# A change to a kernel

A Trainium2 kernel in raw Bass. Each change is traced through the code before it is run; then its result is given, and at the end why.

## The inputs

From the reference program:

~~~python
kernel_name = 'mk_dlrm_tower_d1_rec_r8_269da2'
~~~

The reference program's inputs, by name, type and shape:

~~~text
dense_ctx: float32 [512, 16]
ids: int32 [512, 39]
tbl_0: float32 [12500, 16]
tbl_1: float32 [125000, 16]
tbl_2: float32 [125000, 16]
tbl_3: float32 [125000, 16]
tbl_4: float32 [1250, 16]
tbl_5: float32 [12500, 16]
tbl_6: float32 [12500, 16]
tbl_7: float32 [12500, 16]
tbl_8: float32 [1250, 16]
tbl_9: float32 [125000, 16]
tbl_10: float32 [1000, 16]
tbl_11: float32 [1250, 16]
tbl_12: float32 [1250, 16]
tbl_13: float32 [12500, 16]
tbl_14: float32 [12500, 16]
tbl_15: float32 [1250, 16]
tbl_16: float32 [12500, 16]
tbl_17: float32 [1000, 16]
tbl_18: float32 [1000, 16]
tbl_19: float32 [125000, 16]
tbl_20: float32 [1250, 16]
tbl_21: float32 [12500, 16]
tbl_22: float32 [12500, 16]
tbl_23: float32 [12500, 16]
tbl_24: float32 [1250, 16]
tbl_25: float32 [12500, 16]
tbl_26: float32 [1000, 16]
tbl_27: float32 [1000, 16]
tbl_28: float32 [1000, 16]
tbl_29: float32 [12500, 16]
tbl_30: float32 [1000, 16]
tbl_31: float32 [1250, 16]
tbl_32: float32 [1250, 16]
tbl_33: float32 [125000, 16]
tbl_34: float32 [1000, 16]
tbl_35: float32 [1000, 16]
tbl_36: float32 [1250, 16]
tbl_37: float32 [125000, 16]
tbl_38: float32 [1250, 16]
W_top1: float32 [400, 512]
b_top1: float32 [512]
W_top2: float32 [512, 256]
b_top2: float32 [256]
W_top3: float32 [256, 1]
L0_rec_f0: float32 [1521, 128]
L0_rec_f1: float32 [4992, 128]
L0_rec_f2: float32 [4992, 128]
~~~

## The kernel

This version passes the check below. Parts that the changes do not touch are left out, as marked.

~~~python
from contextlib import ExitStack
import concourse.bass as bass
from concourse import mybir
F32 = mybir.dt.float32
F32R = mybir.dt.float32r
I32 = mybir.dt.int32
ALU = mybir.AluOpType
ACT = mybir.ActivationFunctionType
AX_X = mybir.AxisListType.X
P = 128
NF = 39
D = 16
M = 128
NB = 512
NCHUNK = NB // P
GROUPS = 4
TILES = 4
BT = P // D
BG = BT * TILES
COLS = BG * D
TPC = GROUPS * TILES
NK = NF // 2 + 1
KB = 3
NPROD = -(-NK // KB)
PAIRS = NK * NF
ZB = -(-PAIRS // P)
REST = PAIRS - P * (ZB - 1)
R_HH, R_LH, R_HL = 0, 32, 64
XW = NF + NK - 1
FB = 4
KIND = "ADADADADAD"
NBANK = len(KIND)
SLOTS = TILES * NBANK
WIDTH = [min(FB, NF - FB * j) for j in range(NBANK)]
YB = 4
STT = sum(w for w, k in zip(WIDTH, KIND) if k == "D")
MUL = sum(w for w, k in zip(WIDTH, KIND) if k == "A")
NA = KIND.count("A")
ADDS = NA - 1
STEP = 3
def prod0(q):
    return 7 if q == GROUPS - 1 else 3
def trans0(q):
    return prod0(q) + STEP + 2
L1_LAG = 4
def cur_slot(q):
    return trans0(q) + STEP * (ZB - 1) + L1_LAG + 1
GRAM = 9
GATHER_TILES = 11
H1, H2 = 512, 256
N1, N2 = H1 // P, H2 // P
ND = 16
def stt_count(tile, j):
    return tile * STT + sum(w for w, k in zip(WIDTH[:j + 1], KIND) if k == "D")
def mul_count(tile, j):
    return tile * MUL + sum(w for w, k in zip(WIDTH[:j + 1], KIND) if k == "A")
def krows(k):
    return min(P, PAIRS - P * k)
def build(nc, dense_ctx, ids, tables, w_top1, b_top1, w_top2, b_top2, w_top3, f0, f1, f2,
          identity, sample_mask, out):
    with ExitStack() as ctx:
        def sb(name, shape, dt=F32):
            return ctx.enter_context(nc.sbuf_tensor(name, shape, dt))
        def psum(name, shape):
            return ctx.enter_context(nc.psum_tensor(name, shape, F32))
        def sem(name):
            return ctx.enter_context(nc.semaphore(name))
        ident = sb("ident", [P, P])
        mask = sb("mask", [P, BT])
        ids_sb = sb("ids_sb", [P, NF], I32)
        xg = sb("xg", [P, NF, D])
        xt = sb("xt", [NF, P * D])
        xs = sb("xs", [P, GROUPS, TILES, XW])
        xhl = sb("xhl", [P, GROUPS, TILES, 2, NF + 1], F32R)
# ... lines 75 to 81 left out
        w1_hi = sb("w1_hi", [P, NF * M], F32R)
        w1_lo = sb("w1_lo", [P, NF * M], F32R)
# ... lines 84 to 86 left out
        scaled = sb("scaled", [P, 2, NA, FB * M])
        wa, wb, ws = (scaled[:].rearrange("p u a m -> p (u a m)")[:, i * ZB * M:(i + 1) * ZB * M]
                      .rearrange("p (k m) -> p k m", m=M) for i in range(3))
        pair = sb("pair", [P, 2, FB * M])
        psumg = sb("psumg", [P, 2, FB * M])
        part = sb("part", [P, 2, 4, M])
        half = sb("half", [P, 2, 2, M])
        cur2 = sb("cur2", [P, 2, M])
        cur2_hi = sb("cur2_hi", [P, 2, M], F32R)
        cur2_lo = sb("cur2_lo", [P, 2, M], F32R)
        xd = sb("xd", [P, 2, 2, BT, NF + 1], F32R)
        gs = sb("gs", [P, NF + 1, P])
        w1 = gs[:, 0:NF, :].rearrange("p f m -> p (f m)")
        z1 = sb("z1", [P, P])
# ... lines 101 to 103 left out
        wt1 = sb("wt1", [P, 3, H1])
        wt1d = sb("wt1d", [ND, H1])
        wt2 = sb("wt2", [P, N1, H2])
        wt3 = sb("wt3", [P, N2])
        b1 = sb("b1", [P, N1])
        b2 = sb("b2", [P, N2])
        dn = sb("dn", [P, NCHUNK, ND])
# ... lines 111 to 113 left out
        ysb = sb("ysb", [1, NB])
# ... lines 115 to 117 left out
        m_ps = psum("m_ps", [P, COLS])
        ident_in = sem("ident_in")
        pairs_in = sem("pairs_in")
        pairs_zero = sem("pairs_zero")
        w1_in = sem("w1_in")
        w2_in = sem("w2_in")
        top_in = sem("top_in")
        dense_in = sem("dense_in")
        ids_in = sem("ids_in")
        gathered = sem("gathered")
# ... lines 128 to 131 left out
        w1_high = sem("w1_high")
        w1_low = sem("w1_low")
# ... lines 134 to 146 left out
        mul_done = sem("mul_done")
        add_done = sem("add_done")
        half_done = sem("half_done")
        pair_done = sem("pair_done")
        cur2_ready = sem("cur2_ready")
        cur2_high = sem("cur2_high")
        cur2_low = sem("cur2_low")
        x_low = sem("x_low")
        xd_ready = sem("xd_ready")
        gram_ready = sem("gram_ready")
        gram_out = sem("gram_out")
        z2_kept = sem("z2_kept")
        tail_ready = sem("tail_ready")
        tail_out = sem("tail_out")
        y_out = sem("y_out")
        def wait(eng, s, n):
            if not isinstance(n, int) or n > 0:
                eng.wait_ge(s, n)
        def turn1_count(chunk, piece):
            return chunk * 8 + 1 + piece + 1
        def turn2_count(chunk, q):
            return chunk * 8 + 5 + q + 1
        ids_rows = ids.rearrange("(c p) f -> c p f", p=P)
        out_rows = out.rearrange("(c b) o -> c (o b)", b=P)
        def pair_loads():
            def run(to, k, lo, hi, first):
                while lo < hi:
# ... lines 174 to 184 left out
        pair_list = list(pair_loads())
        block = ctx.enter_context(nc.Block())
        @block.sync
        def _(sp):
            def load_ids(chunk):
                sp.dma_start(ids_sb[:], ids_rows[chunk]).then_inc(ids_in, 16)
            def send(chunk):
                sp.wait_ge(tail_out, 4 * chunk + 4)
                sp.dma_start(out_rows[chunk:chunk + 1], ysb[:, chunk * P:(chunk + 1) * P]).then_inc(y_out, 16)
            load_ids(0)
            sp.dma_start(ident[:], identity).then_inc(ident_in, 16)
            sp.dma_start(mask[:], sample_mask).then_inc(ident_in, 16)
            sp.dma_start(gs[:, 0:NF, :],
                         f1.rearrange("(f g) m -> g f m", g=P)).then_inc(w1_in, 16)
            sp.wait_ge(pairs_zero, 1)
            for to, of in pair_list[0::2]:
                sp.dma_start(to, of).then_inc(pairs_in, 16)
            sp.dma_start(w2[:], f2.rearrange("(f g) m -> g f m", g=P)).then_inc(w2_in, 16)
            sp.wait_ge(gathered, 16 * NF)
            load_ids(1)
            for c in range(2, NCHUNK):
                sp.wait_ge(gathered, 16 * NF * c)
                load_ids(c)
                send(c - 2)
            send(NCHUNK - 2)
            send(NCHUNK - 1)
            sp.wait_ge(y_out, 16 * NCHUNK)
        @block.gpsimd
        def _(pool):
            def gather(feats):
                for f in feats:
                    nc.gpsimd.indirect_dma_start(
                        xg[:, f, :], None, tables[f],
                        bass.IndirectOffsetOnAxis(ap=ids_sb[:, f:f + 1], axis=0)).then_inc(gathered, 16)
            nc.gpsimd.memset(wb, 0.0).then_inc(pairs_zero, 1)
            nc.gpsimd.memset(xhl[:, :, :, 0, NF:].bitcast(F32), 1.0)
            nc.gpsimd.memset(xhl[:, :, :, 1, NF:].bitcast(F32), 0.0)
            nc.gpsimd.memset(z_rest[:].bitcast(F32), 0.0)
            nc.gpsimd.memset(wr[:].bitcast(F32), 0.0).then_inc(zeros_set, 1)
            pool.wait_ge(ids_in, 16)
            gather(range(NF))
            pool.wait_ge(ident_in, 32)
            def chunk(c, first=False, last=False):
                for q in range(GROUPS):
                    for t in range(TILES):
                        tile = c * TPC + q * TILES + t
                        u = t % 2
                        if t == 0:
                            pool.wait_ge(x_low, c * GROUPS + q + 1)
                        wait(pool, gram_ready, tile - 1)
                        nc.gpsimd.tensor_tensor(
                            xd[:, u, :, :, :],
                            mask[:].unsqueeze(1).unsqueeze(3).to_broadcast([P, 2, BT, NF + 1]),
                            xhl[:, q, t, :, :].bitcast(F32).unsqueeze(2).to_broadcast([P, 2, BT, NF + 1]),
                            ALU.mult).then_inc(xd_ready, 1)
                        for a in range(2, NA):
                            pool.wait_ge(mul_done, tile * MUL + FB * (a + 1))
                            wait(pool, add_done, tile * ADDS + a - 2)
                            if a == 2:
                                pool.wait_ge(pair_done, tile + 1)
                            prev = pair[:, u, :] if a == 2 else psumg[:, (a - 1) % 2, :]
                            nc.gpsimd.tensor_tensor(psumg[:, a % 2, :], prev, scaled[:, u, a, :],
                                                    ALU.add).then_inc(add_done, 1)
                        pool.wait_ge(add_done, tile * ADDS + ADDS - 1)
                        wait(pool, cur2_ready, tile - 1)
                        if q == 0 and t == 0 and not last:
                            pool.wait_ge(ids_in, 16 * (c + 2))
                            pool.wait_ge(turned, turn1_count(c, 3))
                        g = psumg[:, (NA - 1) % 2, :].rearrange("p (h m) -> p h m", m=2 * M)
                        nc.gpsimd.tensor_tensor(
                            part[:, u, 2:4, :].rearrange("p h m -> p (h m)"),
                            g[:, 0, :], g[:, 1, :], ALU.add).then_inc(add_done, 1)
                        n = q * TILES + t
                        if n < GATHER_TILES and not last:
                            gather(range(NF * n // GATHER_TILES, NF * (n + 1) // GATHER_TILES))
            chunk(0, first=True)
            with pool.Fori(1, NCHUNK - 1) as c:
                chunk(c)
            chunk(NCHUNK - 1, last=True)
        @block.scalar
        def _(act):
            def turned_dense():
                act.wait_ge(turned, 1)
                nc.scalar.copy(dnt[:], t_ps[0:ND, 0, :]).then_inc(turned_out, 1)
            def turn1_out(chunk, piece, bank):
                act.wait_ge(turned, turn1_count(chunk, piece))
                to = xt[:].rearrange("f (b d) -> f d b", d=D)[:, 4 * piece:4 * piece + 4, :]
                nc.scalar.copy(to, t_ps[0:NF, bank, :].rearrange("f (d b) -> f d b", b=P)
                               ).then_inc(turned_out, 1)
            def turn2_out(chunk, q, bank):
                act.wait_ge(turned, turn2_count(chunk, q))
                of = t_ps[:, bank, 0:TILES * NF].rearrange("p (t f) -> p t f", f=NF)
                nc.scalar.copy(xs[:, q, :, 0:NF], of)
                nc.scalar.copy(xs[:, q, :, NF:XW], of[:, :, 0:XW - NF])
                nc.scalar.copy(xhl[:, q, :, 0, 0:NF], of).then_inc(turned_out, 1)
            def z_high_out(g, k, bank):
                act.wait_ge(z_turned, g * ZB + k + 1)
                wait(act, l1_step, g * ZB + k - 2 if 3 <= k < ZB - 1 else g * ZB)
                of = t_ps[0:krows(k), bank, :]
                if k < ZB - 1:
                    nc.scalar.copy(z_hi[:, k % 3, :], of).then_inc(z_high, 1)
                else:
                    nc.scalar.copy(z_rest[R_LH:R_LH + REST, :], of)
                    nc.scalar.copy(z_rest[R_HH:R_HH + REST, :], of).then_inc(z_high, 1)
            def c_high_out(g, u):
                act.wait_ge(l1_step, (g + 1) * ZB)
                nc.scalar.copy(c_hi[:, u, :], c_ps[:]).then_inc(c_high, 1)
            def cur2_high_out(tile, u):
                act.wait_ge(cur2_ready, tile + 1)
                wait(act, gram_ready, tile - 1)
                nc.scalar.copy(cur2_hi[:, u, :], cur2[:, u, :]).then_inc(cur2_high, 1)
            def keep_z1(c):
                act.wait_ge(z1_sum, GROUPS * (c + 1))
                nc.scalar.copy(z1m[:], z1[:]).then_inc(z1_kept, 1)
            def gram_read(tile, b0):
                act.wait_ge(gram_ready, tile + 1)
                nc.scalar.copy(gs[:, :, b0:b0 + BT],
                               m_ps[:, 0:BT * (NF + 1)].rearrange("p (b f) -> p f b", f=NF + 1)
                               ).then_inc(gram_out, 1)
# ... lines 304 to 321 left out
            def y_read(c):
                act.wait_ge(tail_ready, 4 * c + 4)
                nc.scalar.copy(ysb[:, bass.ds(c * P, P)], m_ps[0:1, 0:P]).then_inc(tail_out, 1)
            def multiply(tile, q, t, j):
                a = KIND[:j].count("A")
                act.wait_ge(y_ready, tile * NBANK + j + 1)
                if a < 2:
                    wait(act, pair_done, tile - 1)
                else:
                    wait(act, add_done, (tile - 2) * ADDS + a - 1)
                for i in range(FB):
                    f = FB * j + i
                    nc.scalar.activation(
                        scaled[:, t % 2, a, i * M:(i + 1) * M],
                        y_ps[:, (t * NBANK + j) % YB, i * M:(i + 1) * M], ACT.Copy,
                        scale=xs[:, q, t, f:f + 1]).then_inc(mul_done, 1)
            for to, of in pair_list[1::2]:
                if to is pair_list[1][0]:
                    act.wait_ge(pairs_zero, 1)
                act.dma_start(to, of).then_inc(pairs_in, 16)
            act.dma_start(dn[:], dense_ctx.rearrange("(c p) n -> p c n", p=P)).then_inc(dense_in, 16)
            act.dma_start(wt1[:], w_top1[0:3 * M, :].rearrange("(k p) n -> p k n", p=P)).then_inc(top_in, 16)
            act.dma_start(wt1d[:], w_top1[3 * M:3 * M + ND, :]).then_inc(top_in, 16)
            act.dma_start(wt2[:], w_top2.rearrange("(k p) n -> p k n", p=P)).then_inc(top_in, 16)
            act.dma_start(wt3[:], w_top3).then_inc(top_in, 16)
            act.dma_start(b1[:], b_top1).then_inc(top_in, 16)
            act.dma_start(b2[:], b_top2).then_inc(top_in, 16)
            act.wait_ge(w1_in, 16)
            nc.scalar.copy(w1_hi[:], w1).then_inc(w1_high, 1)
            act.wait_ge(ws_sum, 1)
# ... lines 352 to 354 left out
            for row in (R_HH, R_HL):
                last = nc.scalar.copy(wr[row:row + REST, :], ws[0:REST, ZB - 1, :])
            last.then_inc(ws_high, 1)
            turned_dense()
            for piece in range(4):
                turn1_out(0, piece, (1 + piece) % 2)
            turn2_out(0, 0, 5 % 2)
            for k in range(ZB):
                z_high_out(0, k, (6 + k) % 2)
            c_high_out(0, 0)
            act.wait_ge(top_in, 96)
            act.wait_ge(ident_in, 32)
            def chunk(c, first=False, last=False):
                bank = 13
                for q in range(GROUPS):
                    prep = not (last and q == GROUPS - 1)
                    g1 = c * GROUPS + q + 1
                    for s in range(SLOTS):
                        t, j = divmod(s, NBANK)
                        tile = c * TPC + q * TILES + t
                        if q == GROUPS - 1 and s == 0:
                            keep_z1(c)
                        if KIND[j] == "A":
                            multiply(tile, q, t, j)
                        if j == 0 and not (first and q == 0 and t < 2):
                            gram_read(tile - 2, (q * BG + (t - 2) * BT) % P)
                        if prep:
                            if q < 3 and s == 1:
                                turn2_out(c, q + 1, bank % 2)
                                bank += 1
                            if q == 3 and 1 <= s <= 4:
                                turn1_out(c + 1, s - 1, bank % 2)
                                bank += 1
                            if q == 3 and s == 6:
                                turn2_out(c + 1, 0, bank % 2)
                                bank += 1
                            k, r = divmod(s - trans0(q) - 1, STEP)
                            if r == 0 and 0 <= k < ZB:
                                z_high_out(g1, k, bank % 2)
                                bank += 1
                            if s == cur_slot(q):
                                c_high_out(g1, (q + 1) % 2)
                        if j == 6 and not (first and q == 0 and t == 0):
                            cur2_high_out(tile - 1, (t + 1) % 2)
                        if not first:
                            if q == 0 and s == NBANK:
                                keep_z2(c - 1)
                            if q == 0 and s == 18:
                                z3_out(c - 1)
                            if q == 0 and s == 26:
                                h1_out(c - 1)
                            if q == 0 and s == 35:
                                h2_out(c - 1)
                            if q == 1 and s == 3:
                                y_read(c - 1)
            chunk(0, first=True)
            with act.Fori(1, NCHUNK - 1) as c:
                chunk(c)
            c = NCHUNK - 1
# ... lines 414 to 419 left out
            h1_out(c)
            h2_out(c)
            y_read(c)
        @block.vector
        def _(dve):
            def products(g, k, q):
                if k == 0:
                    dve.wait_ge(turned_out, turn2_count(*q))
                    nc.vector.tensor_tensor(xhl[:, q[1], :, 1, 0:NF], xs[:, q[1], :, 0:NF],
                                            xhl[:, q[1], :, 0, 0:NF].bitcast(F32),
                                            ALU.subtract).then_inc(x_low, 1)
                    wait(dve, z_turned, g * ZB)
                nk = min(KB, NK - KB * k)
                w = xs[:, q[1], :, KB * k:KB * k + nk + NF - 1]
                ahead = bass.AP(tensor=w.tensor, offset=w.offset,
                                ap=[w.ap[0], w.ap[1], [1, nk], [1, NF]])
                of = xs[:, q[1], :, 0:NF].unsqueeze(2).to_broadcast([P, TILES, nk, NF])
                to = zp[:, :, KB * NF * k:KB * NF * k + nk * NF].rearrange("p t (k f) -> p t k f", f=NF)
                nc.vector.tensor_tensor(to, of, ahead, ALU.mult).then_inc(multiplied, 1)
            def z_low_out(g, k, bank):
                dve.wait_ge(z_high, g * ZB + k + 1)
                r = krows(k)
                high, low = z_hi[:, k % 3, :], z_lo[:, k % 3, :]
                if k == ZB - 1:
                    high, low = z_rest[R_HH:R_HH + REST, :], z_rest[R_HL:R_HL + REST, :]
                nc.vector.tensor_tensor(low, t_ps[0:r, bank, :], high.bitcast(F32),
                                        ALU.subtract).then_inc(z_low, 1)
            def c_low_out(g, u):
                dve.wait_ge(c_high, g + 1)
                nc.vector.tensor_tensor(c_lo[:, u, :], c_ps[:], c_hi[:, u, :].bitcast(F32),
                                        ALU.subtract).then_inc(c_low, 1)
            def z1_out(g, q, kept):
                dve.wait_ge(l1_step, (g + 1) * ZB)
                wait(dve, z1_kept, kept)
                nc.vector.tensor_reduce(z1[:, q * BG:(q + 1) * BG],
                                        c_ps[:].rearrange("m (b d) -> m b d", d=D), AX_X,
                                        ALU.add).then_inc(z1_sum, 1)
# ... lines 457 to 478 left out
                wait(dve, gram_ready, tile - 1)
                nc.vector.tensor_tensor(cur2[:, u, :], half[:, u, 0, :], half[:, u, 1, :],
                                        ALU.add).then_inc(cur2_ready, 1)
            def add_pair(tile, u):
                dve.wait_ge(mul_done, tile * MUL + 2 * FB)
                wait(dve, add_done, (tile - 2) * ADDS + 1)
                nc.vector.tensor_tensor(pair[:, u, :], scaled[:, u, 0, :], scaled[:, u, 1, :],
                                        ALU.add).then_inc(pair_done, 1)
            def cur2_low_out(tile, u):
                dve.wait_ge(cur2_high, tile + 1)
                nc.vector.tensor_tensor(cur2_lo[:, u, :], cur2[:, u, :], cur2_hi[:, u, :].bitcast(F32),
                                        ALU.subtract).then_inc(cur2_low, 1)
            dve.wait_ge(pairs_in, 16 * len(pair_list))
            for k in range(ZB):
                last = nc.vector.tensor_tensor(ws[0:krows(k), k, :], wa[0:krows(k), k, :],
                                               wb[0:krows(k), k, :], ALU.add)
# ... lines 495 to 498 left out
                                        ALU.subtract)
            nc.vector.tensor_tensor(wr[R_LH:R_LH + REST, :], ws[0:REST, ZB - 1, :],
                                    wr[R_HH:R_HH + REST, :].bitcast(F32), ALU.subtract).then_inc(ws_low, 1)
            dve.wait_ge(w1_high, 1)
            nc.vector.tensor_tensor(w1_lo[:], w1, w1_hi[:].bitcast(F32), ALU.subtract).then_inc(w1_low, 1)
            for k in range(NPROD):
                products(0, k, (0, 0))
            for k in range(ZB):
                z_low_out(0, k, (6 + k) % 2)
            c_low_out(0, 0)
            z1_out(0, 0, 0)
            def chunk(c, first=False, last=False):
                bank = 13
                for q in range(GROUPS):
                    prep = not (last and q == GROUPS - 1)
                    g1 = c * GROUPS + q + 1
                    nxt = (c, q + 1) if q < 3 else (c + 1, 0)
                    if prep:
                        bank += 5 if q == 3 else 1
                    for s in range(SLOTS):
                        t, j = divmod(s, NBANK)
                        tile = c * TPC + q * TILES + t
                        if KIND[j] == "D":
                            accumulate(tile, q, t, j)
                        if prep:
                            k, r = divmod(s - prod0(q), STEP)
                            if r == 0 and 0 <= k < NPROD:
                                products(g1, k, nxt)
                            k, r = divmod(s - trans0(q) - 2, STEP)
                            if r == 0 and 0 <= k < ZB:
                                z_low_out(g1, k, bank % 2)
                                bank += 1
                            if s == cur_slot(q) + 1:
                                c_low_out(g1, (q + 1) % 2)
                            if s == cur_slot(q) + 2:
                                z1_out(g1, nxt[1], c + 1 if q == 3 else (c if not first else 0))
                        if j == 3 and not (first and q == 0 and t == 0):
                            finish(tile - 1, (t + 1) % 2)
                        if j == 4:
                            add_pair(tile, t % 2)
                        if j == 6 and not (first and q == 0 and t == 0):
                            cur2_low_out(tile - 1, (t + 1) % 2)
            chunk(0, first=True)
            with dve.Fori(1, NCHUNK - 1) as c:
# ... lines 543 to 547 left out
        def _(pe):
# ... lines 549 to 551 left out
                wait(pe, z_low, g * ZB + k + 1)
            def turn_dense():
                pe.wait_ge(dense_in, 16)
                pe.wait_ge(ident_in, 32)
                for c in range(NCHUNK):
                    last = nc.tensor.transpose(t_ps[0:ND, 0, c * P:(c + 1) * P], dn[:, c, :], ident[:])
                last.then_inc(turned, 1)
            def turn1_waits(chunk, piece, g):
                if piece == 0:
                    pe.wait_ge(gathered, 16 * NF * (chunk + 1))
                if piece < 2:
                    bank_free(g, piece - 2)
                else:
                    pe.wait_ge(turned_out, turn1_count(chunk, piece - 2))
            def turn2_waits(chunk, q, g):
                pe.wait_ge(turned_out, turn1_count(chunk, 3))
                bank_free(g, -2)
            def turn1(piece, bank):
                for i in range(4):
                    d = 4 * piece + i
                    last = nc.tensor.transpose(t_ps[0:NF, bank, i * P:(i + 1) * P], xg[:, :, d], ident[:])
                last.then_inc(turned, 1)
            def turn2(q, bank):
                for t in range(TILES):
                    a = (q * TILES + t) * P
                    last = nc.tensor.transpose(t_ps[:, bank, t * NF:(t + 1) * NF], xt[:, a:a + P],
                                               ident[0:NF, 0:NF])
                last.then_inc(turned, 1)
# ... lines 580 to 621 left out
                nc.tensor.matmul(to, hi, w1_lo[:, w], start=False, stop=False)
                others()
                nc.tensor.matmul(to, lo, w1_hi[:, w], start=False, stop=True).then_inc(y_ready, 1)
            def gram(tile, u, tails):
                wait(pe, gram_out, tile)
                if tails is not None:
                    pe.wait_ge(tail_out, tails)
                pe.wait_ge(xd_ready, tile + 1)
                pe.wait_ge(cur2_high, tile + 1)
                to = m_ps[:, 0:BT * (NF + 1)]
                x_hi, x_lo = (xd[:, u, i, :, :].rearrange("p b f -> p (b f)") for i in range(2))
                nc.tensor.matmul(to, cur2_hi[:, u, :], x_hi, start=True, stop=False)
                nc.tensor.matmul(to, cur2_hi[:, u, :], x_lo, start=False, stop=False)
                pe.wait_ge(cur2_low, tile + 1)
                nc.tensor.matmul(to, cur2_lo[:, u, :], x_hi, start=False, stop=True
                                 ).then_inc(gram_ready, 1)
            def layer3(c, lo, hi):
                if lo == 0:
                    pe.wait_ge(gram_out, TPC * (c + 1))
                for f in range(lo, min(hi, NF)):
                    last = nc.tensor.matmul(m_ps[:, 0:P], w2[:, f, :], gs[:, f, :], start=(f == 0),
                                            stop=(f == NF - 1))
                if hi >= NF:
                    last.then_inc(tail_ready, 1)
# ... lines 646 to 697 left out
            def chunk(c, first=False, last=False):
                bank = 13
                for q in range(GROUPS):
                    prep = not (last and q == GROUPS - 1)
                    g1 = c * GROUPS + q + 1
                    for s in range(SLOTS):
                        t, j = divmod(s, NBANK)
                        tile = c * TPC + q * TILES + t
                        def others():
                            if prep and q < 3 and s == 0:
                                turn2_waits(c, q + 1, g1)
                            if prep and q == 3 and s < 4:
                                turn1_waits(c + 1, s, g1)
                            if prep and q == 3 and s == 5:
                                turn2_waits(c + 1, 0, g1)
                        layer2(tile, q, t, j, g1, others)
                        if prep:
                            if q < 3 and s == 0:
                                turn2(q + 1, bank % 2)
                                bank += 1
                            if q == 3 and s < 4:
                                turn1(s, bank % 2)
                                bank += 1
                            if q == 3 and s == 5:
                                turn2(0, bank % 2)
                                bank += 1
                            k, r = divmod(s - trans0(q), STEP)
                            if r == 0 and 0 <= k < ZB:
                                def after():
                                    if k >= 2:
                                        bank_free(g1, k - 2)
                                    elif q == 3:
                                        pe.wait_ge(turned_out, turn2_count(c + 1, 0))
                                    else:
                                        pe.wait_ge(turned_out, turn2_count(c, q + 1))
                                        bank_free(g1, -1)
                                z_turn(g1, k, bank % 2, after)
                                bank += 1
                            k, r = divmod(s - trans0(q) - L1_LAG, STEP)
                            if r == 0 and 0 <= k < ZB:
                                layer1(g1, k)
                        if j == GRAM and not (first and q == 0 and t == 0):
                            between = not first and 1 <= q * TILES + t <= 4
                            gram(tile - 1, (t + 1) % 2, 4 * (c - 1) + q * TILES + t if between else None)
                        if not first:
                            if q == 0 and 11 <= s <= 17:
                                layer3(c - 1, 6 * (s - 11), 6 * (s - 10))
                            if q == 0 and 21 <= s < 21 + N1:
                                tower1(c - 1, TPC * c + 1, s - 21)
                            if q == 0 and 32 <= s < 32 + N2:
                                tower2(c - 1, TPC * c + 2, s - 32)
                            if q == 1 and s == 1:
                                tower3(c - 1, TPC * c + 3)
# ... lines 751 to 753 left out
            c = NCHUNK - 1
            chunk(c, last=True)
            n = NCHUNK * TPC
            gram(n - 1, 1, None)
            layer3(c, 0, NF)
            for i in range(N1):
                tower1(c, n, i)
# ... lines 761 to 763 left out
def kernel(**inputs):
# ... lines 765 to 770 left out
    def given(name, a):
        a = _np.ascontiguousarray(a)
        arrays[f"in_{name}_dram"] = a
        return nc.dram_tensor(f"in_{name}_dram", a.shape, _mybir.dt.from_np(a.dtype), kind="ExternalInput").ap()
    identity = _np.eye(P, dtype=_np.float32)
    sample_mask = _np.repeat(_np.eye(BT, dtype=_np.float32), D, axis=0)
    args = [given(n, inputs[n]) for n in ("dense_ctx", "ids")]
    args.append([given(f"tbl_{f}", inputs[f"tbl_{f}"]) for f in range(NF)])
    args += [given("W_top1", inputs["W_top1"]),
             given("b_top1", _np.asarray(inputs["b_top1"]).reshape(N1, P).T),
             given("W_top2", inputs["W_top2"]),
             given("b_top2", _np.asarray(inputs["b_top2"]).reshape(N2, P).T),
             given("W_top3", _np.asarray(inputs["W_top3"]).reshape(N2, P).T)]
    args += [given(n, inputs[n]) for n in ("L0_rec_f0", "L0_rec_f1", "L0_rec_f2")]
    args += [given("identity", identity), given("sample_mask", sample_mask)]
    out = nc.dram_tensor("out_0_dram", (NB, 1), _mybir.dt.float32, kind="ExternalOutput").ap()
    build(nc, *args, out)
    r = _run(nc, [arrays], core_ids=[0])
    return r.results[0]["out_0_dram"]
~~~

## The check

Each version is built for the chip and then run in the instruction-level simulator with its race detector on. The run must end, and the outputs must be finite and agree with the reference within bounds. A version can fail by a data race, a semaphore race, a deadlock, NaN or inf, wrong values, a read of memory that it has not written, or a refusal by the build. The simulator fills memory that was never written with NaN and refuses most reads of bytes that still belong to an earlier tile.

## Change 1, to the kernel above

~~~diff
--- before.py
+++ after.py
@@ -19,6 +19,7 @@
 BG = BT * TILES
 COLS = BG * D
 TPC = GROUPS * TILES
+HALF = TILES // 2
 NK = NF // 2 + 1
 KB = 3
 NPROD = -(-NK // KB)
@@ -36,15 +37,30 @@
 STT = sum(w for w, k in zip(WIDTH, KIND) if k == "D")
 MUL = sum(w for w, k in zip(WIDTH, KIND) if k == "A")
 NA = KIND.count("A")
-ADDS = NA - 1
+ADDS = NA
 STEP = 3
+PROD_Q = 3
+PROD_Q3 = 7
+TRANS_LAG = 4
+HIGH_LAG = 0
+LOW_LAG = 1
+T1 = 1
+T1_READ = 0
+T2_SLOT = 5
+T2_READ = 0
+CUR_LAG = 0
+CLOW_LAG = 0
+FIN = 3
+CH = 6
+CL = 6
+GR = 0
 def prod0(q):
-    return 7 if q == GROUPS - 1 else 3
+    return PROD_Q3 if q == GROUPS - 1 else PROD_Q
 def trans0(q):
-    return prod0(q) + STEP + 2
-L1_LAG = 4
+    return prod0(q) + STEP + TRANS_LAG
+L1_LAG = 5
 def cur_slot(q):
-    return trans0(q) + STEP * (ZB - 1) + L1_LAG + 1
+    return trans0(q) + STEP * (ZB - 1) + L1_LAG + CUR_LAG
 GRAM = 9
 GATHER_TILES = 11
 H1, H2 = 512, 256
@@ -57,7 +73,7 @@
 def krows(k):
     return min(P, PAIRS - P * k)
 def build(nc, dense_ctx, ids, tables, w_top1, b_top1, w_top2, b_top2, w_top3, f0, f1, f2,
-          identity, sample_mask, out):
+          identity, out):
     with ExitStack() as ctx:
         def sb(name, shape, dt=F32):
             return ctx.enter_context(nc.sbuf_tensor(name, shape, dt))
@@ -66,7 +82,6 @@
         def sem(name):
             return ctx.enter_context(nc.semaphore(name))
         ident = sb("ident", [P, P])
-        mask = sb("mask", [P, BT])
         ids_sb = sb("ids_sb", [P, NF], I32)
         xg = sb("xg", [P, NF, D])
         xt = sb("xt", [NF, P * D])
@@ -87,14 +102,13 @@
         scaled = sb("scaled", [P, 2, NA, FB * M])
         wa, wb, ws = (scaled[:].rearrange("p u a m -> p (u a m)")[:, i * ZB * M:(i + 1) * ZB * M]
                       .rearrange("p (k m) -> p k m", m=M) for i in range(3))
-        pair = sb("pair", [P, 2, FB * M])
         psumg = sb("psumg", [P, 2, FB * M])
         part = sb("part", [P, 2, 4, M])
         half = sb("half", [P, 2, 2, M])
         cur2 = sb("cur2", [P, 2, M])
         cur2_hi = sb("cur2_hi", [P, 2, M], F32R)
         cur2_lo = sb("cur2_lo", [P, 2, M], F32R)
-        xd = sb("xd", [P, 2, 2, BT, NF + 1], F32R)
+        xd = sb("xd", [P, 2, HALF, BT, 2, NF + 1], F32R)
         gs = sb("gs", [P, NF + 1, P])
         w1 = gs[:, 0:NF, :].rearrange("p f m -> p (f m)")
         z1 = sb("z1", [P, P])
@@ -147,12 +161,12 @@
         mul_done = sem("mul_done")
         add_done = sem("add_done")
         half_done = sem("half_done")
-        pair_done = sem("pair_done")
         cur2_ready = sem("cur2_ready")
         cur2_high = sem("cur2_high")
         cur2_low = sem("cur2_low")
         x_low = sem("x_low")
-        xd_ready = sem("xd_ready")
+        xd_zero = sem("xd_zero")
+        xd_ready = [sem("xd_first"), sem("xd_second")]
         gram_ready = sem("gram_ready")
         gram_out = sem("gram_out")
         z2_kept = sem("z2_kept")
@@ -166,8 +180,7 @@
             return chunk * 8 + 1 + piece + 1
         def turn2_count(chunk, q):
             return chunk * 8 + 5 + q + 1
-        ids_rows = ids.rearrange("(c p) f -> c p f", p=P)
-        out_rows = out.rearrange("(c b) o -> c (o b)", b=P)
+        out_rows = out.rearrange("b o -> o b")
         def pair_loads():
             def run(to, k, lo, hi, first):
                 while lo < hi:
@@ -186,28 +199,37 @@
         block = ctx.enter_context(nc.Block())
         @block.sync
         def _(sp):
-            def load_ids(chunk):
-                sp.dma_start(ids_sb[:], ids_rows[chunk]).then_inc(ids_in, 16)
-            def send(chunk):
-                sp.wait_ge(tail_out, 4 * chunk + 4)
-                sp.dma_start(out_rows[chunk:chunk + 1], ysb[:, chunk * P:(chunk + 1) * P]).then_inc(y_out, 16)
-            load_ids(0)
+            def spread(c, h):
+                q, t = divmod(h * HALF, TILES)
+                if isinstance(c, int) and c == 0 and h < 2:
+                    sp.wait_ge(x_low, 1)
+                wait(sp, gram_ready, c * TPC + HALF * (h - 1))
+                for b in range(BT):
+                    rows = slice(b * D, (b + 1) * D)
+                    sp.dma_start(xd[rows, h % 2, :, b, :, :].bitcast(F32),
+                                 xhl[rows, q, t:t + HALF, :, :].bitcast(F32)).then_inc(xd_ready[h % 2], 16)
+            sp.dma_start(ids_sb[:], ids[0:P]).then_inc(ids_in, 16)
             sp.dma_start(ident[:], identity).then_inc(ident_in, 16)
-            sp.dma_start(mask[:], sample_mask).then_inc(ident_in, 16)
             sp.dma_start(gs[:, 0:NF, :],
                          f1.rearrange("(f g) m -> g f m", g=P)).then_inc(w1_in, 16)
+            sp.dma_start(dn[:], dense_ctx.rearrange("(c p) n -> p c n", p=P)).then_inc(dense_in, 16)
             sp.wait_ge(pairs_zero, 1)
-            for to, of in pair_list[0::2]:
+            for to, of in pair_list:
                 sp.dma_start(to, of).then_inc(pairs_in, 16)
             sp.dma_start(w2[:], f2.rearrange("(f g) m -> g f m", g=P)).then_inc(w2_in, 16)
-            sp.wait_ge(gathered, 16 * NF)
-            load_ids(1)
-            for c in range(2, NCHUNK):
-                sp.wait_ge(gathered, 16 * NF * c)
-                load_ids(c)
-                send(c - 2)
-            send(NCHUNK - 2)
-            send(NCHUNK - 1)
+            sp.dma_start(wt1[:], w_top1[0:3 * M, :].rearrange("(k p) n -> p k n", p=P)).then_inc(top_in, 16)
+            sp.dma_start(wt1d[:], w_top1[3 * M:3 * M + ND, :]).then_inc(top_in, 16)
+            sp.dma_start(wt2[:], w_top2.rearrange("(k p) n -> p k n", p=P)).then_inc(top_in, 16)
+            sp.dma_start(wt3[:], w_top3).then_inc(top_in, 16)
+            sp.dma_start(b1[:], b_top1).then_inc(top_in, 16)
+            sp.dma_start(b2[:], b_top2).then_inc(top_in, 16)
+            sp.wait_ge(xd_zero, 1)
+            def chunk(c):
+                for h in range(GROUPS * TILES // HALF):
+                    spread(c, h)
+            chunk(0)
+            with sp.Fori(1, NCHUNK) as c:
+                chunk(c)
             sp.wait_ge(y_out, 16 * NCHUNK)
         @block.gpsimd
         def _(pool):
@@ -223,26 +245,15 @@
             nc.gpsimd.memset(wr[:].bitcast(F32), 0.0).then_inc(zeros_set, 1)
             pool.wait_ge(ids_in, 16)
             gather(range(NF))
-            pool.wait_ge(ident_in, 32)
             def chunk(c, first=False, last=False):
                 for q in range(GROUPS):
                     for t in range(TILES):
                         tile = c * TPC + q * TILES + t
                         u = t % 2
-                        if t == 0:
-                            pool.wait_ge(x_low, c * GROUPS + q + 1)
-                        wait(pool, gram_ready, tile - 1)
-                        nc.gpsimd.tensor_tensor(
-                            xd[:, u, :, :, :],
-                            mask[:].unsqueeze(1).unsqueeze(3).to_broadcast([P, 2, BT, NF + 1]),
-                            xhl[:, q, t, :, :].bitcast(F32).unsqueeze(2).to_broadcast([P, 2, BT, NF + 1]),
-                            ALU.mult).then_inc(xd_ready, 1)
-                        for a in range(2, NA):
+                        for a in range(1, NA):
                             pool.wait_ge(mul_done, tile * MUL + FB * (a + 1))
-                            wait(pool, add_done, tile * ADDS + a - 2)
-                            if a == 2:
-                                pool.wait_ge(pair_done, tile + 1)
-                            prev = pair[:, u, :] if a == 2 else psumg[:, (a - 1) % 2, :]
+                            wait(pool, add_done, tile * ADDS + a - 1)
+                            prev = scaled[:, u, 0, :] if a == 1 else psumg[:, (a - 1) % 2, :]
                             nc.gpsimd.tensor_tensor(psumg[:, a % 2, :], prev, scaled[:, u, a, :],
                                                     ALU.add).then_inc(add_done, 1)
                         pool.wait_ge(add_done, tile * ADDS + ADDS - 1)
@@ -322,30 +333,22 @@
             def y_read(c):
                 act.wait_ge(tail_ready, 4 * c + 4)
                 nc.scalar.copy(ysb[:, bass.ds(c * P, P)], m_ps[0:1, 0:P]).then_inc(tail_out, 1)
+            def send(c):
+                act.wait_ge(tail_out, 4 * c + 4)
+                act.dma_start(out_rows[:, bass.ds(c * P, P)], ysb[:, bass.ds(c * P, P)]).then_inc(y_out, 16)
+            def load_ids(c):
+                act.dma_start(ids_sb[:], ids[bass.ds(c * P, P)]).then_inc(ids_in, 16)
             def multiply(tile, q, t, j):
                 a = KIND[:j].count("A")
                 act.wait_ge(y_ready, tile * NBANK + j + 1)
-                if a < 2:
-                    wait(act, pair_done, tile - 1)
-                else:
-                    wait(act, add_done, (tile - 2) * ADDS + a - 1)
+                wait(act, add_done, (tile - 2) * ADDS + max(a, 1))
                 for i in range(FB):
                     f = FB * j + i
                     nc.scalar.activation(
                         scaled[:, t % 2, a, i * M:(i + 1) * M],
                         y_ps[:, (t * NBANK + j) % YB, i * M:(i + 1) * M], ACT.Copy,
                         scale=xs[:, q, t, f:f + 1]).then_inc(mul_done, 1)
-            for to, of in pair_list[1::2]:
-                if to is pair_list[1][0]:
-                    act.wait_ge(pairs_zero, 1)
-                act.dma_start(to, of).then_inc(pairs_in, 16)
-            act.dma_start(dn[:], dense_ctx.rearrange("(c p) n -> p c n", p=P)).then_inc(dense_in, 16)
-            act.dma_start(wt1[:], w_top1[0:3 * M, :].rearrange("(k p) n -> p k n", p=P)).then_inc(top_in, 16)
-            act.dma_start(wt1d[:], w_top1[3 * M:3 * M + ND, :]).then_inc(top_in, 16)
-            act.dma_start(wt2[:], w_top2.rearrange("(k p) n -> p k n", p=P)).then_inc(top_in, 16)
-            act.dma_start(wt3[:], w_top3).then_inc(top_in, 16)
-            act.dma_start(b1[:], b_top1).then_inc(top_in, 16)
-            act.dma_start(b2[:], b_top2).then_inc(top_in, 16)
+            turned_dense()
             act.wait_ge(w1_in, 16)
             nc.scalar.copy(w1_hi[:], w1).then_inc(w1_high, 1)
             act.wait_ge(ws_sum, 1)
@@ -355,7 +358,6 @@
             for row in (R_HH, R_HL):
                 last = nc.scalar.copy(wr[row:row + REST, :], ws[0:REST, ZB - 1, :])
             last.then_inc(ws_high, 1)
-            turned_dense()
             for piece in range(4):
                 turn1_out(0, piece, (1 + piece) % 2)
             turn2_out(0, 0, 5 % 2)
@@ -363,7 +365,6 @@
                 z_high_out(0, k, (6 + k) % 2)
             c_high_out(0, 0)
             act.wait_ge(top_in, 96)
-            act.wait_ge(ident_in, 32)
             def chunk(c, first=False, last=False):
                 bank = 13
                 for q in range(GROUPS):
@@ -372,29 +373,31 @@
                     for s in range(SLOTS):
                         t, j = divmod(s, NBANK)
                         tile = c * TPC + q * TILES + t
+                        if q == 0 and s == 0 and not last:
+                            load_ids(c + 1)
                         if q == GROUPS - 1 and s == 0:
                             keep_z1(c)
                         if KIND[j] == "A":
                             multiply(tile, q, t, j)
-                        if j == 0 and not (first and q == 0 and t < 2):
+                        if j == GR and not (first and q == 0 and t < 2):
                             gram_read(tile - 2, (q * BG + (t - 2) * BT) % P)
                         if prep:
-                            if q < 3 and s == 1:
+                            if q < 3 and s == T2_READ:
                                 turn2_out(c, q + 1, bank % 2)
                                 bank += 1
-                            if q == 3 and 1 <= s <= 4:
-                                turn1_out(c + 1, s - 1, bank % 2)
-                                bank += 1
-                            if q == 3 and s == 6:
+                            if q == 3 and s - T1_READ in range(0, 4 * T1, T1):
+                                turn1_out(c + 1, (s - T1_READ) // T1, bank % 2)
+                                bank += 1
+                            if q == 3 and s == T2_SLOT + T2_READ:
                                 turn2_out(c + 1, 0, bank % 2)
                                 bank += 1
-                            k, r = divmod(s - trans0(q) - 1, STEP)
+                            k, r = divmod(s - trans0(q) - HIGH_LAG, STEP)
                             if r == 0 and 0 <= k < ZB:
                                 z_high_out(g1, k, bank % 2)
                                 bank += 1
                             if s == cur_slot(q):
                                 c_high_out(g1, (q + 1) % 2)
-                        if j == 6 and not (first and q == 0 and t == 0):
+                        if j == CH and not (first and q == 0 and t == 0):
                             cur2_high_out(tile - 1, (t + 1) % 2)
                         if not first:
                             if q == 0 and s == NBANK:
@@ -407,6 +410,7 @@
                                 h2_out(c - 1)
                             if q == 1 and s == 3:
                                 y_read(c - 1)
+                                send(c - 1)
             chunk(0, first=True)
             with act.Fori(1, NCHUNK - 1) as c:
                 chunk(c)
@@ -420,6 +424,7 @@
             h1_out(c)
             h2_out(c)
             y_read(c)
+            send(c)
         @block.vector
         def _(dve):
             def products(g, k, q):
@@ -479,15 +484,13 @@
                 wait(dve, gram_ready, tile - 1)
                 nc.vector.tensor_tensor(cur2[:, u, :], half[:, u, 0, :], half[:, u, 1, :],
                                         ALU.add).then_inc(cur2_ready, 1)
-            def add_pair(tile, u):
-                dve.wait_ge(mul_done, tile * MUL + 2 * FB)
-                wait(dve, add_done, (tile - 2) * ADDS + 1)
-                nc.vector.tensor_tensor(pair[:, u, :], scaled[:, u, 0, :], scaled[:, u, 1, :],
-                                        ALU.add).then_inc(pair_done, 1)
             def cur2_low_out(tile, u):
                 dve.wait_ge(cur2_high, tile + 1)
                 nc.vector.tensor_tensor(cur2_lo[:, u, :], cur2[:, u, :], cur2_hi[:, u, :].bitcast(F32),
                                         ALU.subtract).then_inc(cur2_low, 1)
+            nc.vector.memset(xd[:].bitcast(F32), 0.0).then_inc(xd_zero, 1)
+            dve.wait_ge(w1_high, 1)
+            nc.vector.tensor_tensor(w1_lo[:], w1, w1_hi[:].bitcast(F32), ALU.subtract).then_inc(w1_low, 1)
             dve.wait_ge(pairs_in, 16 * len(pair_list))
             for k in range(ZB):
                 last = nc.vector.tensor_tensor(ws[0:krows(k), k, :], wa[0:krows(k), k, :],
@@ -499,11 +502,11 @@
                                         ALU.subtract)
             nc.vector.tensor_tensor(wr[R_LH:R_LH + REST, :], ws[0:REST, ZB - 1, :],
                                     wr[R_HH:R_HH + REST, :].bitcast(F32), ALU.subtract).then_inc(ws_low, 1)
-            dve.wait_ge(w1_high, 1)
-            nc.vector.tensor_tensor(w1_lo[:], w1, w1_hi[:].bitcast(F32), ALU.subtract).then_inc(w1_low, 1)
-            for k in range(NPROD):
+            for k in range(2):
                 products(0, k, (0, 0))
             for k in range(ZB):
+                if k + 2 < NPROD:
+                    products(0, k + 2, (0, 0))
                 z_low_out(0, k, (6 + k) % 2)
             c_low_out(0, 0)
             z1_out(0, 0, 0)
@@ -524,19 +527,17 @@
                             k, r = divmod(s - prod0(q), STEP)
                             if r == 0 and 0 <= k < NPROD:
                                 products(g1, k, nxt)
-                            k, r = divmod(s - trans0(q) - 2, STEP)
+                            k, r = divmod(s - trans0(q) - LOW_LAG, STEP)
                             if r == 0 and 0 <= k < ZB:
                                 z_low_out(g1, k, bank % 2)
                                 bank += 1
-                            if s == cur_slot(q) + 1:
+                            if s == cur_slot(q) + CLOW_LAG:
                                 c_low_out(g1, (q + 1) % 2)
-                            if s == cur_slot(q) + 2:
+                            if s == cur_slot(q) + CLOW_LAG + 1:
                                 z1_out(g1, nxt[1], c + 1 if q == 3 else (c if not first else 0))
-                        if j == 3 and not (first and q == 0 and t == 0):
+                        if j == FIN and not (first and q == 0 and t == 0):
                             finish(tile - 1, (t + 1) % 2)
-                        if j == 4:
-                            add_pair(tile, t % 2)
-                        if j == 6 and not (first and q == 0 and t == 0):
+                        if j == CL and not (first and q == 0 and t == 0):
                             cur2_low_out(tile - 1, (t + 1) % 2)
             chunk(0, first=True)
             with dve.Fori(1, NCHUNK - 1) as c:
@@ -552,7 +553,7 @@
                 wait(pe, z_low, g * ZB + k + 1)
             def turn_dense():
                 pe.wait_ge(dense_in, 16)
-                pe.wait_ge(ident_in, 32)
+                pe.wait_ge(ident_in, 16)
                 for c in range(NCHUNK):
                     last = nc.tensor.transpose(t_ps[0:ND, 0, c * P:(c + 1) * P], dn[:, c, :], ident[:])
                 last.then_inc(turned, 1)
@@ -622,14 +623,15 @@
                 nc.tensor.matmul(to, hi, w1_lo[:, w], start=False, stop=False)
                 others()
                 nc.tensor.matmul(to, lo, w1_hi[:, w], start=False, stop=True).then_inc(y_ready, 1)
-            def gram(tile, u, tails):
+            def gram(tile, groups, n, tails):
                 wait(pe, gram_out, tile)
                 if tails is not None:
                     pe.wait_ge(tail_out, tails)
-                pe.wait_ge(xd_ready, tile + 1)
+                pe.wait_ge(xd_ready[n // HALF % 2], 16 * BT * groups)
                 pe.wait_ge(cur2_high, tile + 1)
-                to = m_ps[:, 0:BT * (NF + 1)]
-                x_hi, x_lo = (xd[:, u, i, :, :].rearrange("p b f -> p (b f)") for i in range(2))
+                to = m_ps[:, 0:BT * (NF + 1)].rearrange("p (b f) -> p b f", f=NF + 1)
+                u = n % 2
+                x_hi, x_lo = (xd[:, n // HALF % 2, n % HALF, :, i, :] for i in range(2))
                 nc.tensor.matmul(to, cur2_hi[:, u, :], x_hi, start=True, stop=False)
                 nc.tensor.matmul(to, cur2_hi[:, u, :], x_lo, start=False, stop=False)
                 pe.wait_ge(cur2_low, tile + 1)
@@ -706,19 +708,19 @@
                         def others():
                             if prep and q < 3 and s == 0:
                                 turn2_waits(c, q + 1, g1)
-                            if prep and q == 3 and s < 4:
-                                turn1_waits(c + 1, s, g1)
-                            if prep and q == 3 and s == 5:
+                            if prep and q == 3 and s in range(0, 4 * T1, T1):
+                                turn1_waits(c + 1, s // T1, g1)
+                            if prep and q == 3 and s == T2_SLOT:
                                 turn2_waits(c + 1, 0, g1)
                         layer2(tile, q, t, j, g1, others)
                         if prep:
                             if q < 3 and s == 0:
                                 turn2(q + 1, bank % 2)
                                 bank += 1
-                            if q == 3 and s < 4:
-                                turn1(s, bank % 2)
-                                bank += 1
-                            if q == 3 and s == 5:
+                            if q == 3 and s in range(0, 4 * T1, T1):
+                                turn1(s // T1, bank % 2)
+                                bank += 1
+                            if q == 3 and s == T2_SLOT:
                                 turn2(0, bank % 2)
                                 bank += 1
                             k, r = divmod(s - trans0(q), STEP)
@@ -738,7 +740,9 @@
                                 layer1(g1, k)
                         if j == GRAM and not (first and q == 0 and t == 0):
                             between = not first and 1 <= q * TILES + t <= 4
-                            gram(tile - 1, (t + 1) % 2, 4 * (c - 1) + q * TILES + t if between else None)
+                            n = q * TILES + t - 1
+                            gram(tile - 1, c * GROUPS + n // TILES + 1, n % TPC,
+                                 4 * (c - 1) + n + 1 if between else None)
                         if not first:
                             if q == 0 and 11 <= s <= 17:
                                 layer3(c - 1, 6 * (s - 11), 6 * (s - 10))
@@ -754,7 +758,7 @@
             c = NCHUNK - 1
             chunk(c, last=True)
             n = NCHUNK * TPC
-            gram(n - 1, 1, None)
+            gram(n - 1, n // TILES, TPC - 1, None)
             layer3(c, 0, NF)
             for i in range(N1):
                 tower1(c, n, i)
@@ -773,7 +777,6 @@
         arrays[f"in_{name}_dram"] = a
         return nc.dram_tensor(f"in_{name}_dram", a.shape, _mybir.dt.from_np(a.dtype), kind="ExternalInput").ap()
     identity = _np.eye(P, dtype=_np.float32)
-    sample_mask = _np.repeat(_np.eye(BT, dtype=_np.float32), D, axis=0)
     args = [given(n, inputs[n]) for n in ("dense_ctx", "ids")]
     args.append([given(f"tbl_{f}", inputs[f"tbl_{f}"]) for f in range(NF)])
     args += [given("W_top1", inputs["W_top1"]),
@@ -782,7 +785,7 @@
              given("b_top2", _np.asarray(inputs["b_top2"]).reshape(N2, P).T),
              given("W_top3", _np.asarray(inputs["W_top3"]).reshape(N2, P).T)]
     args += [given(n, inputs[n]) for n in ("L0_rec_f0", "L0_rec_f1", "L0_rec_f2")]
-    args += [given("identity", identity), given("sample_mask", sample_mask)]
+    args += [given("identity", identity)]
     out = nc.dram_tensor("out_0_dram", (NB, 1), _mybir.dt.float32, kind="ExternalOutput").ap()
     build(nc, *args, out)
     r = _run(nc, [arrays], core_ids=[0])
~~~

### Trace

1. The diff, hunk by hunk.
- Constants: `HALF` = 2; `ADDS` 4 to 5; slot lags are named and shifted (`trans0` = 10, or 14 for q=3; `L1_LAG` 5; `cur_slot` 33, or 37).
- Buffers: `mask` and `pair` go. `xd` becomes `[P,2,HALF,BT,2,NF+1]`.
- Semaphores: `pair_done` goes, `xd_zero` is new, `xd_ready` becomes a pair. `ident_in` totals 16.
- `out_rows`, `ids` rows: new DRAM views.
- SP: `spread` DMAs from `xhl` to `xd`, all weight loads, its own loop.
- Pool: no `xd` product; adds begin at a=1.
- ACT: `send`, `load_ids`, a new `multiply` wait, earlier `turned_dense`, new slots.
- DVE: `add_pair` goes, an `xd` memset and an early `w1_lo` come, `products` interleaves with `z_low_out`, new slots.
- PE: `ident_in` 16, new `gram` addressing and waits.
- Host: no `sample_mask`.

2. Shape and content of `xd`. Destination `xd[rows, h % 2, :, b, :, :]` is [16,2,2,40]; source `xhl[rows, q, t:t+HALF, :, :]` is [16,2,2,40]. Rows 16b to 16b+15 go to column block b, which is what `repeat(eye(8),16)` selected. Both sides are F32 views, so there is no cast on the hardware queue. Off-diagonal zeros come from `memset(xd[:].bitcast(F32), 0.0)`, and SP passes `xd_zero` first. PE learns of them through `xd_ready`. The memset operand is a full contiguous tensor with six dims; whether the builder folds these is not printed. It is contiguous in each partition, so it has a single-run form. This stays a small build risk.

3. `xd_ready` counts. For each q, h=2q feeds semaphore 0 and h=2q+1 feeds semaphore 1, each with 8 DMAs of 16, or 128.
- First: tile 0 gives groups=1, wait 128 on semaphore 0.
- Middle: c=1, q=0, t=0 gives n=-1; groups = 4 + (-1) + 1 = 4; n%16=15 picks semaphore 1, inner tile 1, u=1. That is tile 15, correct.
- Last: groups = 64//4 = 16, wait 2048, n=15.

Can a later group's partial increments satisfy an earlier wait? `wait(sp, gram_ready, c * TPC + HALF * (h - 1))` holds group h until both grams of group h-2 finish, for example h=2 waits 2. Each wait therefore needs every one of its DMAs. The Trainium skill warns about two in-flight DMAs sharing a semaphore; here only the full total is awaited. The same wait closes the overwrite of `xd` after its reads.

4. Who orders `xhl` before `spread` for h≥2, where no `x_low` wait is printed? For q=1, `x_low` comes in DVE slot 3 of q=0. h=2 needs gram 1, on PE in slot 29, which waits `cur2_low` 2, from DVE slot 26. DVE is strict FIFO, and the write at slot 3 precedes. For the next chunk, h=0 needs 16(c+1)-2 grams; tile 13's `cur2_low` is DVE slot 26 of q=3, after `x_low` in slot 7. Closed by `pe.wait_ge(cur2_low, tile + 1)`.

5. Who orders the ones column, `xhl[:, :, :, 0, NF:]`, written by Pool, before SP reads it? `pairs_zero` is incremented too early to cover it. `zeros_set` follows these memsets. ACT's `wr` copies must follow the `wr` memset; the printed lines do not show that wait, and lines 352 to 354 are left out. If ACT waits there, then `turn2_out(0,0)`, `turned_out` and `x_low` 1 carry the order to SP. This is the riskiest read; nothing printed breaks it.

6. Reuse of `xhl`: chunk c+1's `turn2_out` for q=0 is in slot 5 of q=3. Its PE turn follows grams 0 to 3, which waited for the DMAs reading that quarter. For q+1 in q<3, the old reads ended with chunk c-1's grams; the last, tile 15, issues in slot 9 of chunk c, before q=2 rewrites quarter 3. Closed by program order on PE and `act.wait_ge(turned, ...)`.

7. Adds. `NA`=5: a=1..4 gives four, `part` is the fifth, matching `ADDS`=5. Writes go psumg[1], [0], [1], [0]; `part` reads psumg[0] after `add_done` tile*5+4. The next a=1 waits tile*5, so psumg[1] is free. `scaled` reuse: tile 2 a=0 and a=1 wait 1 (the add that reads both); a=4 waits 4. For tiles 0 and 1 the value is at most -1 and is skipped. The body of `finish` is partly left out; its wait on `add_done` is not shown.

8. `ids_sb`: ACT's `load_ids(c+1)` has no explicit wait. At c=0, ACT has passed `turn1_out(0, 3)`, whose PE turn waited `gathered` 624. At c=1, it passed `turn1_out` pieces in q=3 of chunk 0, after 1248. The gathers reading the ids are complete. Pool then waits `16 * (c + 2)`; loads are chunk by chunk, 1 to 3. The initial load uses `ids[0:P]`.

9. `send`: it waits `tail_out` 4c+4, after `y_read` on the same queue. Chunks 0, 1, 2 come from c=1..3 and chunk 3 from the tail: `y_out` 64. SP runs 4*8 groups over chunks 0 to 3, and its last need is gram_ready 62, before the final grams use it. No cycle there.

10. Slots, ZB=7, NPROD=7. `z_turn` k needs products through k+1 (128(k+1) columns against 117 per product); PE is at slot prod0+7+3k, DVE at prod0+3+3k. In the prologue, products 0 and 1 come first, then product k+2 before `z_low_out` k, so each wait has its source ahead. Product k+2 begins at column 117(k+2), beyond block k's end 128(k+1) for k≤4.
- `z_high` k=3..5 waits layer1 k-3, PE slot trans0+3k-4, earlier than trans0+3k.
- Layer1 k=6 is at 33; its `z_low` is DVE slot 29. `c_high` at 33, then `c_low` at 33, then `z1_out` at 34: DVE order keeps `z1_out` behind `c_high`, so `c_ps` has no ACT/DVE collision.
- q=3: 37, 37, 38, still below 40.

11. Banks of `t_ps`: PE, ACT and DVE all count 1+7 for q<3 and 5+7 for q=3. Turn pieces occupy slots 0 to 3, the second turn slot 5, z blocks from 14. Reads at lag 0 follow the PE turn by `turned`. Piece 2 waits piece 0's read, so no cycle appears. `bank_free` and `z_turn` are partly left out.

12. Prologue. `turned_dense` needs `dense_in` and `ident_in` 16, both sent before SP's `pairs_zero` wait. `w1_high` then needs only `w1_in`, so DVE's early wait for it does not depend on `ws_sum`. `top_in` has six DMAs, 96. The Pool and ACT waits for `ident_in` 32 are removed; the PE one is 16.

13. `gram` operands: `xd[:, ., ., :, i, :]` is [128,8,40] with unit inner step, output [128,8,40], 320 columns in one bank. Start and stop flags are unchanged. SBUF growth is 5120-4096-32 = 992 bytes, small.

14. No fault was followed to a failure. Remaining doubt: the six-dim memset, the unseen `zeros_set` wait, and left-out bodies. The riskiest new access is the SP read of `xhl`, closed for later groups by `gram_ready` through `cur2_low`, and for the first by `x_low`. A pass is forecast.

Verdict before the run: it passes the check (chance of passing: 76 in 100).

### Result

The version passed the check.

## Why change 1 passed

A near version failed with a semaphore race:

~~~text
SemaphoreRace: PE (I-8486) waits for semaphore $136 xd_ready >= 128, which can be met by SP (I-157) (incremented it to 16), SP (I-158) (incremented it to 32), SP (I-159) (incremented it to 48), SP (I-160) (incremented it to 64), SP (I-161) (incremented it to 80), SP (I-162) (incremented it to 96), SP (I-163) (incremented it to 112), SP (I-164) (incremented it to 128) and also by SP (I-166) (incremented it to 144), SP (I-167) (incremented it to 160), SP (I-168) (incremented it to 176), SP (I-169) (incremented it to 192), SP (I-170) (incremented it to 208), SP (I-171) (incremented it to 224), SP (I-172) (incremented it to 240), SP (I-173) (incremented it to 256): on hardware the wait may pass  [cut]
~~~

From that version to this one (the hunks that bear on the fault; 6 others are left out):

~~~diff
--- before.py
+++ after.py
@@ -167,5 +167,5 @@
         x_low = sem("x_low")
         xd_zero = sem("xd_zero")
-        xd_ready = sem("xd_ready")
+        xd_ready = [sem("xd_first"), sem("xd_second")]
         gram_ready = sem("gram_ready")
         gram_out = sem("gram_out")
@@ -201,18 +200,14 @@
         @block.sync
         def _(sp):
-            def load_ids(chunk):
-                sp.dma_start(ids_sb[:], ids_rows[bass.ds(chunk * P, P)]).then_inc(ids_in, 16)
-            def send(chunk):
-                sp.wait_ge(tail_out, 4 * chunk + 4)
-                sp.dma_start(out_rows[:, bass.ds(chunk * P, P)], ysb[:, bass.ds(chunk * P, P)]).then_inc(y_out, 16)
             def spread(c, h):
                 q, t = divmod(h * HALF, TILES)
-                sp.wait_ge(x_low, c * GROUPS + q + 1)
+                if isinstance(c, int) and c == 0 and h < 2:
+                    sp.wait_ge(x_low, 1)
                 wait(sp, gram_ready, c * TPC + HALF * (h - 1))
                 for b in range(BT):
                     rows = slice(b * D, (b + 1) * D)
                     sp.dma_start(xd[rows, h % 2, :, b, :, :].bitcast(F32),
-                                 xhl[rows, q, t:t + HALF, :, :].bitcast(F32)).then_inc(xd_ready, 16)
-            load_ids(0)
+                                 xhl[rows, q, t:t + HALF, :, :].bitcast(F32)).then_inc(xd_ready[h % 2], 16)
+            sp.dma_start(ids_sb[:], ids[0:P]).then_inc(ids_in, 16)
             sp.dma_start(ident[:], identity).then_inc(ident_in, 16)
             sp.dma_start(gs[:, 0:NF, :],
@@ -627,9 +624,9 @@
                 others()
                 nc.tensor.matmul(to, lo, w1_hi[:, w], start=False, stop=True).then_inc(y_ready, 1)
-            def gram(tile, halves, n, tails):
+            def gram(tile, groups, n, tails):
                 wait(pe, gram_out, tile)
                 if tails is not None:
                     pe.wait_ge(tail_out, tails)
-                pe.wait_ge(xd_ready, 16 * BT * halves)
+                pe.wait_ge(xd_ready[n // HALF % 2], 16 * BT * groups)
                 pe.wait_ge(cur2_high, tile + 1)
                 to = m_ps[:, 0:BT * (NF + 1)].rearrange("p (b f) -> p b f", f=NF + 1)
@@ -745,5 +742,5 @@
                             between = not first and 1 <= q * TILES + t <= 4
                             n = q * TILES + t - 1
-                            gram(tile - 1, c * TPC // HALF + n // HALF + 1, n % TPC,
+                            gram(tile - 1, c * GROUPS + n // TILES + 1, n % TPC,
                                  4 * (c - 1) + n + 1 if between else None)
                         if not first:
@@ -762,5 +759,5 @@
             chunk(c, last=True)
             n = NCHUNK * TPC
-            gram(n - 1, n // HALF, TPC - 1, None)
+            gram(n - 1, n // TILES, TPC - 1, None)
             layer3(c, 0, NF)
             for i in range(N1):
~~~

The easiest place to break was the completion count of the `spread` DMAs. `wait(sp, gram_ready, c * TPC + HALF * (h - 1))` gives -2 for h=0 and 0 for h=1, and the helper skips both. So the first two groups, eight DMAs each, can be in flight together.

The near version put both on one `xd_ready`. Its message shows PE waiting for 128 while I-157 to I-164 bring the count to 128 and I-166 to I-173 carry it to 256. Increments from the second group could fill the count for the first.

The passing version has `xd_ready = [sem("xd_first"), sem("xd_second")]`. SP increments `xd_ready[h % 2]`, and `gram` waits on `xd_ready[n // HALF % 2]` for `16 * BT * groups`. The next user of semaphore 0, h=2, waits for `gram_ready` 2. Grams 0 and 1 have then both passed their wait for 128, so only group 0's eight DMAs can meet it.

The rule comes from the message, and the Trainium skill's page on DMA agrees: with two DMAs in flight on one semaphore, a wait can pass before the first has landed, and it asks for one semaphore per in-flight slot. Both versions share the `gram_ready` wait; the split by half is what protects this one.

The trace in hindsight. Step 3 decided it: it asked whether a later group's increments could meet an earlier wait and closed that with the `gram_ready` line. Two false details. Step 9: "its last need is gram_ready 62"; with c=3 and h=7 the code gives 48 + 12 = 60. Step 10: "z_turn k needs products through k+1" fails at k=6, since products end at 6. Neither alters the conclusion. Step 5 on `zeros_set`, step 7 on `finish` and step 11 on `bank_free` and `z_turn` rested on left-out lines. The pass settles, for the build and simulator, that the six-dim `memset` is accepted and that the `xhl` ones-column read drew no report; the chip is not run.

To carry over. When groups of DMAs replace a compute instruction as producer, check for each wait which groups can be in flight on its semaphore. Groups in flight together need separate semaphores unless each wait counts them all, and the next group on the same one must be held until the earlier wait has passed or the increments it counts have all arrived.
